# Start-up reordering of a graph-layer plus expert-FFN kernel: input load order, aliased staging of weights, first tiles peeled out of the engine loops, and a moved exponential

A Trainium2 kernel in raw Bass, reviewed for correctness before it was run.

## The reference

~~~python
import numpy as np
import jax
import jax.numpy as jnp
def _softmax(x, axis=-1):
    return jax.nn.softmax(x, axis=axis)
def _gelu(x):
    return jax.nn.gelu(x, approximate=True)
def _silu(x):
    return jax.nn.silu(x)
def _sigmoid(x):
    return jax.nn.sigmoid(x)
def _layernorm(x, axis=-1, eps=1e-05):
    m = jnp.mean(x, axis=axis, keepdims=True)
    v = jnp.var(x, axis=axis, keepdims=True)
    return (x - m) / jnp.sqrt(v + eps)
def _scatter_add(tgt, idx, src, axis=0):
    return tgt.at[idx].add(src)
def _segment_sum(src, seg, n):
    return jax.ops.segment_sum(src, seg, n)
kernel_name = 'mk_adj_ffn_d1_adj_r2_a2baca'
def setup_inputs(seed: int=0):
    np.random.seed(seed)
    _w = jnp.asarray
    def _rec_inputs():
        import jax
        import jax.numpy as jnp
        _gk = jax.random.key(seed)
        x = -0.0002928 + 1 * jax.random.normal(jax.random.fold_in(_gk, 1), (3327, 256), jnp.float32)
        _a = jax.random.bernoulli(jax.random.fold_in(_gk, 2), 0.00240457, (3327, 3327))
        adj = _a.astype(jnp.int32)
        return (x, adj)
    x, adj = _rec_inputs()
    def _L0_gnn_setup():
        import jax, jax.numpy as jnp
        import numpy as np
        N, D_IN, D_OUT = (4096, 256, 256)
        key = jax.random.key(seed)
        ks = jax.random.split(key, 8)
        scale_in = 1.0 / np.sqrt(D_IN)
        scale_cat = 1.0 / np.sqrt(2 * D_OUT)
        return {'x': jax.random.normal(ks[0], (N, D_IN), dtype=jnp.float32), 'adj': jax.random.randint(ks[1], (N, N), 0, 2, dtype=jnp.int32), 'W_self': jax.random.uniform(ks[2], (D_IN, D_OUT), jnp.float32, -scale_in, scale_in), 'b_self': jax.random.uniform(ks[3], (D_OUT,), jnp.float32, -scale_in, scale_in), 'W_nb': jax.random.uniform(ks[4], (D_IN, D_OUT), jnp.float32, -scale_in, scale_in), 'b_nb': jax.random.uniform(ks[5], (D_OUT,), jnp.float32, -scale_in, scale_in), 'W_comb': jax.random.uniform(ks[6], (2 * D_OUT, D_OUT), jnp.float32, -scale_cat, scale_cat), 'b_comb': jax.random.uniform(ks[7], (D_OUT,), jnp.float32, -scale_cat, scale_cat)}
    _L0_gnn_all = _L0_gnn_setup()
    _L0_gnn_in = {k: v for k, v in _L0_gnn_all.items() if k in ('W_self', 'b_self', 'W_nb', 'b_nb', 'W_comb', 'b_comb')}
    del _L0_gnn_all
    def _L0_ffn_setup():
        import jax, jax.numpy as jnp
        import numpy as np
        N_DIM = 256
        HEADS = 8
        NUM_EXPERTS = 32768
        NUM_KEYS = 128
        DIM_KEY = 128
        TOPK = 16
        SCALE = 0.02
        key = jax.random.key(seed)
        k0, k1, k2, k3, k4 = jax.random.split(key, 5)
        x = jax.random.normal(k0, (1, 1024, N_DIM), dtype=jnp.float32)
        W_q = jax.random.normal(k1, (N_DIM, 2 * HEADS * DIM_KEY), dtype=jnp.float32) * SCALE
        keys = jax.random.normal(k2, (HEADS, NUM_KEYS, 2, DIM_KEY), dtype=jnp.float32) * SCALE
        down_embed = jax.random.normal(k3, (NUM_EXPERTS, N_DIM), dtype=jnp.float32) * SCALE
        up_embed = jax.random.normal(k4, (NUM_EXPERTS, N_DIM), dtype=jnp.float32) * SCALE
        return {'x': x, 'W_q': W_q, 'keys': keys, 'down_embed': down_embed, 'up_embed': up_embed}
    _L0_ffn_all = _L0_ffn_setup()
    _L0_ffn_in = {k: v for k, v in _L0_ffn_all.items() if k in ('W_q', 'keys', 'down_embed', 'up_embed')}
    del _L0_ffn_all
    return {'x': x, 'adj': adj, 'L0_gnn_W_self': _L0_gnn_in['W_self'], 'L0_gnn_b_self': _L0_gnn_in['b_self'], 'L0_gnn_W_nb': _L0_gnn_in['W_nb'], 'L0_gnn_b_nb': _L0_gnn_in['b_nb'], 'L0_gnn_W_comb': _L0_gnn_in['W_comb'], 'L0_gnn_b_comb': _L0_gnn_in['b_comb'], 'L0_ffn_W_q': _L0_ffn_in['W_q'], 'L0_ffn_keys': _L0_ffn_in['keys'], 'L0_ffn_down_embed': _L0_ffn_in['down_embed'], 'L0_ffn_up_embed': _L0_ffn_in['up_embed']}
def reference(x, adj, L0_gnn_W_self, L0_gnn_b_self, L0_gnn_W_nb, L0_gnn_b_nb, L0_gnn_W_comb, L0_gnn_b_comb, L0_ffn_W_q, L0_ffn_keys, L0_ffn_down_embed, L0_ffn_up_embed):
    import jax
    import jax.numpy as jnp
    def _L0_gnn_ref(x, adj, W_self, b_self, W_nb, b_nb, W_comb, b_comb):
        import jax, jax.numpy as jnp
        import numpy as np
        N, D_IN, D_OUT = (4096, 256, 256)
        mask = (adj > 0).astype(x.dtype)
        deg = jnp.sum(mask, axis=1, keepdims=True)
        agg = mask @ x / jnp.maximum(deg, 1.0)
        self_f = x @ W_self + b_self
        nb_f = agg @ W_nb + b_nb
        combined = jnp.concatenate([self_f, nb_f], axis=-1)
        out = combined @ W_comb + b_comb
        return jax.nn.relu(out)
    def _L0_ffn_ref(x, W_q, keys, down_embed, up_embed):
        import jax, jax.numpy as jnp
        import numpy as np
        N_DIM = 256
        HEADS = 8
        NUM_EXPERTS = 32768
        NUM_KEYS = 128
        DIM_KEY = 128
        TOPK = 16
        SCALE = 0.02
        b, n, d = x.shape
        q = (x @ W_q).reshape(b, n, 2, HEADS, DIM_KEY).transpose(2, 0, 1, 3, 4)
        sim = jnp.einsum('pbnhd,hkpd->pbnhk', q, keys)
        sx, ix = jax.lax.top_k(sim[0], TOPK)
        sy, iy = jax.lax.top_k(sim[1], TOPK)
        all_scores = (sx[..., :, None] + sy[..., None, :]).reshape(b, n, HEADS, TOPK * TOPK)
        scores, pk_idx = jax.lax.top_k(all_scores, TOPK)
        w_down = down_embed[pk_idx]
        w_up = up_embed[pk_idx]
        h = jnp.einsum('bnd,bnhkd->bnhk', x, w_down)
        h = jax.nn.gelu(h, approximate=False)
        h = jax.nn.softmax(scores, axis=-1) * h
        return jnp.einsum('bnhk,bnhkd->bnd', h, w_up)
    x = x + _L0_gnn_ref(_layernorm(x, axis=-1), adj, L0_gnn_W_self, L0_gnn_b_self, L0_gnn_W_nb, L0_gnn_b_nb, L0_gnn_W_comb, L0_gnn_b_comb)
    x = x + _L0_ffn_ref(_layernorm(x, axis=-1)[None], L0_ffn_W_q, L0_ffn_keys, L0_ffn_down_embed, L0_ffn_up_embed)[0]
    return x
_drawn_inputs = setup_inputs
def setup_inputs(seed=0):
    import zlib
    import numpy as np
    out = dict(_drawn_inputs(seed))
    spreads = {}
    factors = {'L0_gnn_b_self': 6.226,
     'L0_gnn_b_nb': 5.268,
     'L0_gnn_b_comb': 3.171,
     'L0_ffn_W_q': 8.0,
     'L0_ffn_keys': 8.0,
     'L0_ffn_down_embed': 8.0,
     'L0_ffn_up_embed': 8.0}
    for name, (base, spread) in spreads.items():
        noise = np.random.default_rng([zlib.crc32(name.encode()), seed]).standard_normal(out[name].shape)
        drawn = base * np.exp(spread * noise) if base else spread * noise
        out[name] = jnp.asarray(drawn.astype(out[name].dtype))
    for name, factor in factors.items():
        out[name] = (out[name] * factor).astype(out[name].dtype)
    return out
~~~

## The kernel before

This version passed the check below.

~~~python
from contextlib import ExitStack
import numpy as np
import concourse.bass as bass
from concourse import mybir
from concourse.alu_op_type import AluOpType as ALU
ACT = mybir.ActivationFunctionType
AX = mybir.AxisListType
F32, F16, BF16, I32 = mybir.dt.float32, mybir.dt.float16, mybir.dt.bfloat16, mybir.dt.int32
P = 128
D = 256
KD = D // P
HEADS, KEYS, TOPK = 8, 128, 16
EPS = 1e-5
UP = 2048.0
TAKEN = -(2.0 ** 127)
RECTS = [(0, 1, 16), (1, 1, 8), (2, 2, 5), (4, 4, 3), (8, 8, 1)]
SLOTS = [(i0 + a) * TOPK + b for i0, ni, nj in RECTS for a in range(ni) for b in range(nj)]
S = len(SLOTS)
assert all(i * TOPK + j in SLOTS for i in range(TOPK) for j in range(TOPK) if (i + 1) * (j + 1) <= TOPK)
def graph_and_experts(nc, x, adj_t, wself_t, wnb_t, wcomb, bcols, bcomb, wq_t, keys_t, down_t, up, out):
    N = x.shape[0]
    T = (N + P - 1) // P
    LAST = N - (T - 1) * P
    CA = 20
    PH = 2 * HEADS
    assert T % 2 == 0
    GROUPS = [(T * g // 4, T * (g + 1) // 4) for g in range(4)]
    with ExitStack() as ctx:
        def sb(name, shape, dt=F32):
            return ctx.enter_context(nc.sbuf_tensor(name, shape, dt))
        def psum(name, shape, dt=F32):
            return ctx.enter_context(nc.psum_tensor(name, shape, dt))
        def sem(name):
            return ctx.enter_context(nc.semaphore(name))
        xs = sb("xs", [P, T, D])
        hi = sb("hi", [P, T, D + 2], F16)
        lo = sb("lo", [P, T, D], F16)
        x1 = sb("x1", [P, T, D])
        wsim = sb("wsim", [P, KD, PH * KEYS])
        wab = sb("wab", [P, 4, D])
        cpart = sb("cpart", [1, 3, D], BF16)
        cbias = sb("cbias", [3, D], BF16)
        up_rows = sb("up_rows", [3, P], BF16)
        down_sb = sb("down_sb", [P, KD, S])
        up_sb = sb("up_sb", [S, D])
        ident = sb("ident", [P, P])
        neg_half = sb("neg_half", [P, T])
        eps = sb("eps", [P, T])
        minus_one = sb("minus_one", [P, 1])
        gelu_all = sb("gelu_all", [P, T, S])
        wn_in = sb("wn_in", [P, KD, D])
        b_in = sb("b_in", [P, 4])
        bc_in = sb("bc_in", [1, D])
        x1_flat = x1[:].rearrange("p t d -> p (t d)")
        wq_in = x1_flat[:, 0:PH * D].rearrange("p (q d) -> p q d", q=PH)
        keys_in = x1_flat[:, PH * D:PH * (D + KEYS)].rearrange("p (q k) -> p q k", q=PH)
        ws_in = x1_flat[:, PH * (D + KEYS):PH * (D + KEYS) + KD * D].rearrange("p (k d) -> p k d", k=KD)
        wc_in = gelu_all[:].rearrange("p t s -> p (t s)")[:, 0:4 * D].rearrange("p (k d) -> p k d", k=4)
        st6 = sb("st6", [P, T, 6])
        mv = sb("mv", [P, T, 2])
        rs0 = sb("rs0", [P, T])
        rs1 = sb("rs1", [P, T])
        rs2 = sb("rs2", [P, T])
        raw = sb("raw", [P, 2, T, P], I32)
        inv = sb("inv", [P, CA, P], BF16)
        mask = sb("mask", [P, 2, T, P], F16)
        deg1 = sb("deg1", [P, 2])
        rdeg = sb("rdeg", [P, 2])
        aggn = sb("aggn", [P, D])
        xs_cur = sb("xs_cur", [P, 2, D])
        x_cur = sb("x_cur", [P, 2, D])
        lhs4 = sb("lhs4", [P, 4, P])
        r1 = sb("r1", [P, D])
        st6b = sb("st6b", [P, 6])
        mvb = sb("mvb", [P, 2])
        veps = sb("veps", [P, 1])
        rstd = sb("rstd", [P, 1])
        x2 = sb("x2", [P, D])
        x2t = sb("x2t", [P, KD, P])
        sim_sb = sb("sim_sb", [P, 2, PH, KEYS])
        cvec = sim_sb[0:1, 0, 0:6].rearrange("p (n a) k -> p n (a k)", n=3)
        hpair = sb("hpair", [P, 2, S])
        rest = sb("rest", [P, 4, KEYS])
        s16 = sb("s16", [P, 2, 2, HEADS, TOPK])
        cand = sb("cand", [P, 2, HEADS, S])
        top = sb("top", [P, HEADS, TOPK])
        drop = sb("drop", [P, HEADS, TOPK])
        e16 = sb("e16", [P, HEADS, TOPK])
        taken = sb("taken", [P, HEADS, S])
        rem1 = sb("rem1", [P, HEADS, S])
        rem2 = sb("rem2", [P, HEADS, S])
        below = sb("below", [P, HEADS, S])
        e1 = sb("e1", [P, HEADS, S])
        sel = sb("sel", [P, HEADS, S])
        zsum = sb("zsum", [P, HEADS])
        zrec = sb("zrec", [P, HEADS])
        prob = sb("prob", [P, HEADS, S])
        half4, half2 = sel[:, 0:4], sel[:, 4:6]
        coef = sb("coef", [P, S])
        w = sb("w", [P, S])
        wt = sb("wt", [S, P])
        up_keep = sb("up_keep", [P, D])
        out_sb = sb("out_sb", [P, 2, D])
        agg_ps = [psum(f"agg_ps{b}", [P, 512]) for b in range(2)]
        tp_ps = psum("tp_ps", [P, 4, P])
        ob_bank = psum("ob_bank", [P, 512])
        ob_ps = ob_bank[:, 0:D]
        sim_ps = [psum(f"sim_ps{b}", [P, 4, KEYS]) for b in range(2)]
        tp2_ps = psum("tp2_ps", [P, 512])
        up_ps = psum("up_ps", [P, 512])
        h_ps, wt_ps = tp2_ps[:, D:D + S], up_ps[0:S, D:D + P]
        x_in = [sem(f"x_in{g}") for g in range(len(GROUPS))]
        fold_in, small_in, expert_in = sem("fold_in"), sem("small_in"), sem("expert_in")
        filled, ident_ready, zeroed = sem("filled"), sem("ident_ready"), sem("zeroed")
        stat_steps, stats_x, rstd_x = sem("stat_steps"), sem("stats_x"), sem("rstd_x")
        scale_x, xs_ready, hi_ready, lo_ready = sem("scale_x"), sem("xs_ready"), sem("hi_ready"), sem("lo_ready")
        lo_last = sem("lo_last")
        folded, fold_kept, cvec_ready, bias_in = sem("folded"), sem("fold_kept"), sem("cvec_ready"), sem("bias_in")
        raw_loaded, xs_loaded, x_loaded, stored = (
            [sem(f"{n}_{e}") for e in ("even", "odd")] for n in ("raw_loaded", "xs_loaded", "x_loaded", "stored"))
        inv_ready, mask_act, mask_rest = sem("inv_ready"), sem("mask_act"), sem("mask_rest")
        agg_done, deg_step, rdeg_ready, aggn_ready = sem("agg_done"), sem("deg_step"), sem("rdeg_ready"), sem("aggn_ready")
        tp_done, lhs_ready, ob_done, r1_ready, x1_ready = (
            sem("tp_done"), sem("lhs_ready"), sem("ob_done"), sem("r1_ready"), sem("x1_ready"))
        st_step, mv_ready, veps_step, rstd_ready, x2_ready = (
            sem("st_step"), sem("mv_ready"), sem("veps_step"), sem("rstd_ready"), sem("x2_ready"))
        tp2_done, x2t_ready, sim_done, sim_ready, h_done, h_ready, gelu_ready = (
            sem("tp2_done"), sem("x2t_ready"), sem("sim_done"), sem("sim_ready"), sem("h_done"), sem("h_ready"),
            sem("gelu_ready"))
        ranked, cand_ready, below_ready, e1_ready, top_ready, drop_ready, e16_ready, taken_ready, z_step, zrec_ready = (
            sem("ranked"), sem("cand_ready"), sem("below_ready"), sem("e1_ready"), sem("top_ready"),
            sem("drop_ready"), sem("e16_ready"), sem("taken_ready"), sem("z_step"), sem("zrec_ready"))
        up_kept = sem("up_kept")
        steps = [sem("steps_even"), sem("steps_odd")]
        pool_step, w_ready, wt_done, wt_ready, up_done, out_ready = (
            sem("pool_step"), sem("w_ready"), sem("wt_done"), sem("wt_ready"), sem("up_done"), sem("out_ready"))
        apart_dve, apart_act, apart_pool, apart_pe = sem("apart_dve"), sem("apart_act"), sem("apart_pool"), sem("apart_pe")
        def wait_apart(eng, s, value, own):
            eng.wait_ge(s, value)
            eng.sem_inc(own, 1)
        def tiles_loop(eng, first, last, offsets, step):
            lo_i = 2 - min(offsets) + (-min(offsets)) % 2
            n2 = (T - 1 - max(offsets) - lo_i + 1) // 2
            for i in range(first, lo_i):
                step(i, i % 2, lambda off, i=i: 0 <= i + off < T)
            with eng.Fori(lo_i // 2, lo_i // 2 + n2) as pair:
                step(pair * 2, 0, lambda off: True)
                step(pair * 2 + 1, 1, lambda off: True)
            for i in range(lo_i + 2 * n2, last + 1):
                step(i, i % 2, lambda off, i=i: 0 <= i + off < T)
        def loads(t, b):
            return 8 * (t - b) + 16
        def at_least(eng, s, value):
            if type(value) is not int or value > 0:
                eng.wait_ge(s, value)
        block = ctx.enter_context(nc.Block())
        @block.sync
        def _(sp):
            for g, (t0, t1) in enumerate(GROUPS[:-1]):
                sp.dma_start(xs[:, t0:t1, :], x[t0 * P:t1 * P, :].rearrange("(t p) d -> p t d", p=P)).then_inc(x_in[g], 16)
            t0 = GROUPS[-1][0]
            sp.dma_start(xs[:, t0:T - 1, :],
                         x[t0 * P:(T - 1) * P, :].rearrange("(t p) d -> p t d", p=P)).then_inc(x_in[-1], 16)
            sp.wait_ge(zeroed, 1)
            sp.dma_start(xs[0:LAST, T - 1, :], x[(T - 1) * P:N, :]).then_inc(x_in[-1], 16)
            def load_small():
                sp.dma_start(wc_in, wcomb.rearrange("(c p) d -> p c d", p=P)).then_inc(small_in, 16)
                sp.dma_start(wn_in[:], wnb_t.rearrange("(c p) d -> p c d", p=P)).then_inc(small_in, 16)
                sp.dma_start(ws_in, wself_t.rearrange("(c p) d -> p c d", p=P)).then_inc(small_in, 16)
                sp.dma_start(b_in[:], bcols).then_inc(small_in, 16)
                sp.dma_start(bc_in[:], bcomb).then_inc(small_in, 16)
            def spread_bias():
                sp.wait_ge(cvec_ready, 6)
                sp.dma_start(cbias[:], cpart[:]).then_inc(bias_in, 16)
            def load_raw(t, b):
                at_least(sp, inv_ready, t - 1)
                at_least(sp, mask_rest, t - 1)
                sp.dma_start(raw[:, b], adj_t[bass.ds(t, 1)].rearrange("o p c i -> (o p) c i")).then_inc(raw_loaded[b], 16)
            def load_cur(t, b):
                if type(t) is int and t == 0:
                    sp.wait_ge(xs_ready, T)
                at_least(sp, tp_done, t - 1)
                at_least(sp, x1_ready, t - 1)
                sp.dma_start(xs_cur[:, b], xs[:, bass.ds(t, 1), :].rearrange("p o d -> p (o d)")).then_inc(xs_loaded[b], 16)
                rows = LAST if type(t) is int and t == T - 1 else P
                sp.dma_start(x_cur[0:rows, b], x[bass.ds(t * P, rows), :]).then_inc(x_loaded[b], 16)
            def store(t, b):
                sp.wait_ge(out_ready, t + 1)
                rows = LAST if type(t) is int and t == T - 1 else P
                sp.dma_start(out[bass.ds(t * P, rows), :], out_sb[0:rows, b]).then_inc(stored[b], 16)
            def step(i, b, live):
                if live(5):
                    load_raw(i + 5, 1 - b)
                if type(i) is int and i == -5:
                    load_small()
                    sp.dma_start(wq_in, wq_t).then_inc(fold_in, 16)
                    sp.dma_start(keys_in, keys_t).then_inc(fold_in, 16)
                    sp.dma_start(down_sb[:], down_t.rearrange("(c p) s -> p c s", p=P)).then_inc(expert_in, 16)
                    sp.dma_start(up_sb[:], up).then_inc(expert_in, 16)
                if type(i) is int and i == -4:
                    spread_bias()
                if live(3):
                    load_cur(i + 3, 1 - b)
                if live(-4):
                    store(i - 4, b)
            tiles_loop(sp, -5, T + 3, (-4, 5), step)
            for b in range(2):
                sp.wait_ge(stored[b], 8 * T)
        @block.gpsimd
        def _(pool):
            pool.memset(ident[:], 0.0).then_inc(filled, 1)
            pool.memset(neg_half[:], -0.5).then_inc(filled, 1)
            pool.memset(eps[:], EPS).then_inc(filled, 1)
            pool.memset(up_rows[:], UP).then_inc(filled, 1)
            pool.memset(hi[:, :, D:D + 2], 1.0).then_inc(filled, 1)
            pool.memset(x_cur[:], 0.0).then_inc(filled, 1)
            pool.wait_ge(filled, 6)
            pool.affine_select(out=ident[:], in_=ident[:], compare_op=ALU.not_equal, fill=1.0, base=0,
                               pattern=[[-1, P]], channel_multiplier=1).then_inc(ident_ready, 1)
            def rstd_of_x(g):
                r = slice(*GROUPS[g])
                pool.wait_ge(stats_x, GROUPS[g][1])
                pool.tensor_tensor(rs0[:, r], mv[:, r, 1], eps[:, r], ALU.add).then_inc(rstd_x, 1)
                pool.wait_ge(rstd_x, 2 * g + 1)
                pool.tensor_tensor(rs1[:, r], rs0[:, r], neg_half[:, r], ALU.pow).then_inc(rstd_x, 1)
            def low_of_x(g):
                r = slice(*GROUPS[g])
                pool.wait_ge(hi_ready, g + 1)
                pool.tensor_tensor(lo[:, r], xs[:, r], hi[:, r, 0:D], ALU.subtract).then_inc(lo_ready, 1)
            def pairs(t, b):
                wait_apart(pool, ranked, 4 * t + 4, apart_pool)
                slot = 0
                for i0, ni, nj in RECTS:
                    o = cand[:, b, :, slot:slot + ni * nj].rearrange("p h (i j) -> p h i j", j=nj)
                    sx = s16[:, b, 0, :, i0:i0 + ni].rearrange("p h (i o) -> p h i o", o=1)
                    sy = s16[:, b, 1, :, 0:nj].rearrange("p h (o j) -> p h o j", o=1)
                    last = pool.tensor_tensor(o, sx.to_broadcast([P, HEADS, ni, nj]),
                                              sy.to_broadcast([P, HEADS, ni, nj]), ALU.add)
                    slot += ni * nj
                last.then_inc(cand_ready, 1)
            def fall(t, b):
                at_least(pool, e1_ready, t)
                wait_apart(pool, cand_ready, t + 1, apart_pool)
                pool.tensor_tensor(below[:], cand[:, b], cand[:, b, :, 0:1].to_broadcast([P, HEADS, S]),
                                   ALU.subtract).then_inc(below_ready, 1)
            def fall_top(t):
                at_least(pool, e16_ready, t)
                wait_apart(pool, top_ready, t + 1, apart_pool)
                pool.tensor_tensor(drop[:], top[:], top[:, :, 0:1].to_broadcast([P, HEADS, TOPK]),
                                   ALU.subtract).then_inc(drop_ready, 1)
            def weigh(t):
                def chain(n):
                    wait_apart(pool, pool_step, 5 * t + n, apart_pool)
                pool.wait_ge(e1_ready, t + 1)
                wait_apart(pool, taken_ready, t + 1, apart_pool)
                pool.tensor_tensor(sel[:], e1[:], taken[:], ALU.mult).then_inc(pool_step, 1)
                chain(1)
                wait_apart(pool, zrec_ready, t + 1, apart_pool)
                pool.tensor_tensor(prob[:], sel[:],
                                   zrec[:].rearrange("p (h o) -> p h o", o=1).to_broadcast([P, HEADS, S]),
                                   ALU.mult).then_inc(pool_step, 1)
            def sum_heads(t):
                def chain(n):
                    wait_apart(pool, pool_step, 5 * t + n, apart_pool)
                chain(2)
                pool.tensor_tensor(half4, prob[:, 0:4], prob[:, 4:8], ALU.add).then_inc(pool_step, 1)
                chain(3)
                pool.tensor_tensor(half2, half4[:, 0:2], half4[:, 2:4], ALU.add).then_inc(pool_step, 1)
                chain(4)
                pool.tensor_tensor(coef[:], half2[:, 0], half2[:, 1], ALU.add).then_inc(pool_step, 1)
                chain(5)
            def scale_by_gelu(t, b):
                at_least(pool, wt_done, t)
                wait_apart(pool, gelu_ready, t + 2 - b, apart_pool)
                pool.tensor_tensor(w[:], coef[:], gelu_all[:, bass.ds(t, 1), :].rearrange("p o s -> p (o s)"),
                                   ALU.mult).then_inc(w_ready, 1)
            def residual(t, b):
                wait_apart(pool, r1_ready, t + 1, apart_pool)
                wait_apart(pool, x_loaded[b], loads(t, b), apart_pool)
                pool.tensor_tensor(x1[:, bass.ds(t, 1), :].rearrange("p o d -> p (o d)"), r1[:], x_cur[:, b],
                                   ALU.add).then_inc(x1_ready, 1)
            def rstd_of(t):
                wait_apart(pool, mv_ready, t + 1, apart_pool)
                pool.tensor_tensor(veps[:], mvb[:, 1:2], eps[:, 0:1], ALU.add).then_inc(veps_step, 1)
                wait_apart(pool, veps_step, t + 1, apart_pool)
                pool.tensor_tensor(rstd[:], veps[:], neg_half[:, 0:1], ALU.pow).then_inc(rstd_ready, 1)
            def finish(t, b):
                if type(t) is not int or t > 1:
                    pool.wait_ge(stored[b], loads(t, b) - 16)
                wait_apart(pool, up_kept, t + 1, apart_pool)
                pool.tensor_tensor(out_sb[:, b], up_keep[:], x1[:, bass.ds(t, 1), :].rearrange("p o d -> p (o d)"),
                                   ALU.add).then_inc(out_ready, 1)
            def mask_part(t, b):
                wait_apart(pool, raw_loaded[b], loads(t, b), apart_pool)
                if type(t) is not int or t > 1:
                    wait_apart(pool, agg_done, t - 1, apart_pool)
                pool.tensor_scalar(mask[:, b, CA:T], raw[:, b, CA:T], 1.0, 0.0, ALU.min,
                                   ALU.max).then_inc(mask_rest, 1)
            def step(i, b, live):
                if live(-2):
                    fall_top(i - 2)
                if live(-1):
                    pairs(i - 1, 1 - b)
                if live(2):
                    residual(i + 2, b)
                if live(-2):
                    weigh(i - 2)
                if live(2):
                    rstd_of(i + 2)
                if live(-2):
                    sum_heads(i - 2)
                    scale_by_gelu(i - 2, b)
                if live(-3):
                    finish(i - 3, 1 - b)
                if live(-1):
                    fall(i - 1, 1 - b)
                if live(4):
                    mask_part(i + 4, b)
            rstd_of_x(0)
            rstd_of_x(1)
            low_of_x(0)
            rstd_of_x(2)
            low_of_x(1)
            rstd_of_x(3)
            low_of_x(2)
            tiles_loop(pool, -2, T + 2, (-3, 4), step)
        @block.scalar
        def _(act):
            def keep_wab():
                act.wait_ge(folded, 1)
                act.copy(wab[:, 0:2], tp_ps[:].rearrange("p (a b) k -> p a (b k)", a=2)).then_inc(fold_kept, 1)
                act.wait_ge(folded, 2)
                act.copy(wab[:, 2:4], tp2_ps[:].rearrange("p (a d) -> p a d", a=2)).then_inc(fold_kept, 1)
            def keep_wsim(n):
                act.wait_ge(folded, 4 + n)
                act.copy(wsim[:, n % 2, (n // 2) * 512:(n // 2 + 1) * 512],
                         sim_ps[n % 2][:].rearrange("p a k -> p (a k)")).then_inc(fold_kept, 1)
            def high_of_x(g):
                r = slice(*GROUPS[g])
                act.wait_ge(xs_ready, GROUPS[g][1])
                act.copy(hi[:, r, 0:D], xs[:, r]).then_inc(hi_ready, 1)
            def mask_inv(t, b):
                act.wait_ge(raw_loaded[b], loads(t, b))
                at_least(act, mask_act, t)
                act.activation(inv[:], raw[:, b, 0:CA], ACT.Relu, bias=1.0, scale=-1.0).then_inc(inv_ready, 1)
            def mask_of(t, b):
                act.wait_ge(inv_ready, t + 1)
                at_least(act, agg_done, t - 1)
                act.activation(mask[:, b, 0:CA], inv[:], ACT.Relu, bias=1.0, scale=-1.0).then_inc(mask_act, 1)
            def mean(t, b):
                act.wait_ge(rdeg_ready, t + 1)
                act.activation(aggn[:], agg_ps[b][:, 0:D], ACT.Copy, scale=rdeg[:, b:b + 1]).then_inc(aggn_ready, 1)
            def keep_lhs(t):
                act.wait_ge(tp_done, t + 1)
                act.copy(lhs4[:], tp_ps[:]).then_inc(lhs_ready, 1)
            def relu(t):
                act.wait_ge(ob_done, t + 1)
                at_least(act, x1_ready, t)
                act.activation(r1[:], ob_ps, ACT.Relu, scale=1.0 / UP).then_inc(r1_ready, 1)
            def keep_x2t(t):
                act.wait_ge(tp2_done, t + 1)
                act.copy(x2t[:].rearrange("p k n -> p (k n)"), tp2_ps[:, 0:D]).then_inc(x2t_ready, 1)
            def keep_sim(t, b, g):
                act.wait_ge(sim_done, 4 * t + g + 1)
                at_least(act, ranked, 4 * t - 4)
                act.copy(sim_sb[:, b, 4 * g:4 * g + 4], sim_ps[g % 2][:]).then_inc(sim_ready, 1)
            def keep_h(t, b):
                if b == 0:
                    at_least(act, gelu_ready, t)
                act.wait_ge(h_done, t + 1)
                act.copy(hpair[:, b], h_ps).then_inc(h_ready, 1)
            def gelu_two(t):
                wait_apart(act, h_ready, t + 2, apart_act)
                act.activation(gelu_all[:, bass.ds(t, 2), :], hpair[:], ACT.Gelu).then_inc(gelu_ready, 2)
            def exp(t):
                act.wait_ge(below_ready, t + 1)
                at_least(act, pool_step, 5 * t - 4)
                act.activation(e1[:], below[:], ACT.Exp).then_inc(e1_ready, 1)
            def exp_top(t):
                act.wait_ge(drop_ready, t + 1)
                at_least(act, z_step, t)
                act.activation(e16[:], drop[:], ACT.Exp).then_inc(e16_ready, 1)
            def mark(t):
                act.wait_ge(top_ready, t + 1)
                at_least(act, pool_step, 5 * t - 4)
                act.activation(taken[:], rem2[:], ACT.Relu, bias=minus_one[:], scale=2.0 / TAKEN).then_inc(taken_ready, 1)
            def keep_up(t):
                act.wait_ge(up_done, t + 1)
                at_least(act, out_ready, t)
                act.copy(up_keep[:], up_ps[:, 0:D]).then_inc(up_kept, 1)
            def keep_wt(t):
                act.wait_ge(wt_done, t + 1)
                act.copy(wt[:], wt_ps).then_inc(wt_ready, 1)
            def step(i, b, live):
                if live(-2):
                    exp_top(i - 2)
                if live(2):
                    mean(i + 2, b)
                if live(1):
                    keep_sim(i + 1, 1 - b, 0)
                if live(2):
                    keep_lhs(i + 2)
                if live(-3):
                    keep_up(i - 3)
                if live(-2):
                    mark(i - 2)
                if live(1):
                    keep_sim(i + 1, 1 - b, 1)
                if b and live(0):
                    gelu_two(i - 1)
                if live(2):
                    relu(i + 2)
                if live(1):
                    keep_sim(i + 1, 1 - b, 2)
                    keep_sim(i + 1, 1 - b, 3)
                    keep_h(i + 1, 1 - b)
                if type(i) is int and i == -2:
                    for n in range(4, 8):
                        keep_wsim(n)
                masking = live(4)
                if masking:
                    mask_inv(i + 4, b)
                if live(2):
                    keep_x2t(i + 2)
                if masking:
                    mask_of(i + 4, b)
                if live(-2):
                    keep_wt(i - 2)
                if live(-1):
                    exp(i - 1)
            high_of_x(0)
            high_of_x(1)
            mask_inv(0, 0)
            mask_of(0, 0)
            high_of_x(2)
            high_of_x(3)
            keep_wab()
            mask_inv(1, 1)
            mask_of(1, 1)
            for n in range(4):
                keep_wsim(n)
            tiles_loop(act, -2, T + 2, (-3, 4), step)
        @block.vector
        def _(dve):
            dve.memset(xs[:, T - 1, :], 0.0).then_inc(zeroed, 1)
            dve.memset(minus_one[:], -1.0).then_inc(zeroed, 1)
            def stats_of_x(g):
                t0, t1 = GROUPS[g]
                dve.wait_ge(x_in[g], 32 if t1 == T else 16)
                for t in range(t0, t1):
                    dve.bn_stats(st6[:, t], xs[:, t]).then_inc(stat_steps, 1)
                for t in range(t0, t1):
                    dve.wait_ge(stat_steps, t + 1)
                    dve.bn_aggr(mv[:, t], st6[:, t]).then_inc(stats_x, 1)
            def normalise_x(g):
                t0, t1 = GROUPS[g]
                dve.wait_ge(rstd_x, 2 * g + 2)
                dve.tensor_scalar(rs2[:, t0:t1], rs1[:, t0:t1], UP, None, ALU.mult).then_inc(scale_x, 1)
                dve.wait_ge(scale_x, g + 1)
                for t in range(t0, t1):
                    dve.tensor_scalar(xs[:, t], xs[:, t], mv[:, t, 0:1], rs2[:, t:t + 1], ALU.subtract,
                                      ALU.mult).then_inc(xs_ready, 1)
            stats_of_x(0)
            stats_of_x(1)
            normalise_x(0)
            stats_of_x(2)
            normalise_x(1)
            stats_of_x(3)
            for t in range(2):
                dve.wait_ge(raw_loaded[t], 16)
                dve.tensor_scalar(mask[:, t, CA:T], raw[:, t, CA:T], 1.0, 0.0, ALU.min, ALU.max).then_inc(mask_rest, 1)
                normalise_x(2 + t)
            dve.wait_ge(folded, 3)
            dve.wait_ge(small_in, 80)
            dve.tensor_tensor(cvec[:, 0], up_ps[0:1, 0:D], bc_in[:], ALU.add).then_inc(cvec_ready, 1)
            for n in range(3):
                dve.wait_ge(cvec_ready, 2 * n + 1)
                dve.tensor_copy(cpart[:, n], cvec[:, n]).then_inc(cvec_ready, 1)
                if n < 2:
                    dve.wait_ge(cvec_ready, 2 * n + 2)
                    dve.tensor_tensor(cvec[:, n + 1], cvec[:, n], cpart[:, n], ALU.subtract).then_inc(cvec_ready, 1)
            r = slice(*GROUPS[3])
            dve.wait_ge(hi_ready, 4)
            dve.tensor_tensor(lo[:, r], xs[:, r], hi[:, r, 0:D], ALU.subtract).then_inc(lo_last, 1)
            def degree(t, b):
                dve.wait_ge(agg_done, t + 1)
                dve.tensor_scalar(deg1[:, b:b + 1], agg_ps[b][:, D:D + 1], 1.0, None, ALU.max).then_inc(deg_step, 1)
                dve.wait_ge(deg_step, t + 1)
                dve.reciprocal(rdeg[:, b:b + 1], deg1[:, b:b + 1]).then_inc(rdeg_ready, 1)
            count = [0, 0]
            def signal(ins, b):
                count[b] += 1
                ins.then_inc(steps[b], 1)
                return count[b]
            def rank(t, b, sb_, g):
                wait_apart(dve, sim_ready, 4 * t + g + 1, apart_dve)
                if type(t) is not int or t > 1:
                    wait_apart(dve, cand_ready, t - 1, apart_dve)
                rows = range(4 * g, 4 * g + 4)
                best = [s16[:, b, q // HEADS, q % HEADS] for q in rows]
                done = [signal(dve.max(best[k][:, 0:8], sim_sb[:, b, q]), sb_) for k, q in enumerate(rows)]
                for k, q in enumerate(rows):
                    dve.wait_ge(steps[sb_], done[k])
                    done[k] = signal(dve.match_replace(rest[:, k], best[k][:, 0:8], sim_sb[:, b, q], TAKEN), sb_)
                for k in range(4):
                    dve.wait_ge(steps[sb_], done[k])
                    last = dve.max(best[k][:, 8:16], rest[:, k])
                    if k < 3:
                        signal(last, sb_)
                last.then_inc(ranked, 1)
            def take(t, b, sb_, h0):
                hs = range(h0, h0 + 4)
                if h0 == 0:
                    wait_apart(dve, cand_ready, t + 1, apart_dve)
                    if type(t) is not int or t > 0:
                        wait_apart(dve, drop_ready, t, apart_dve)
                        wait_apart(dve, taken_ready, t, apart_dve)
                n = {h: signal(dve.max(top[:, h, 0:8], cand[:, b, h]), sb_) for h in hs}
                for h in hs:
                    dve.wait_ge(steps[sb_], n[h])
                    n[h] = signal(dve.match_replace(rem1[:, h], top[:, h, 0:8], cand[:, b, h], TAKEN), sb_)
                for h in hs:
                    dve.wait_ge(steps[sb_], n[h])
                    n[h] = signal(dve.max(top[:, h, 8:16], rem1[:, h]), sb_)
                for h in hs:
                    dve.wait_ge(steps[sb_], n[h])
                    last = dve.match_replace(rem2[:, h], top[:, h, 8:16], rem1[:, h], TAKEN)
                    if h < HEADS - 1:
                        signal(last, sb_)
                if h0 + 4 == HEADS:
                    last.then_inc(top_ready, 1)
            def norm(t):
                dve.wait_ge(e16_ready, t + 1)
                dve.tensor_reduce(zsum[:], e16[:], AX.X, ALU.add).then_inc(z_step, 1)
                dve.wait_ge(z_step, t + 1)
                at_least(dve, pool_step, 5 * t - 3)
                dve.reciprocal(zrec[:], zsum[:]).then_inc(zrec_ready, 1)
            def stats(t):
                wait_apart(dve, x1_ready, t + 1, apart_dve)
                dve.bn_stats(st6b[:], x1[:, bass.ds(t, 1), :].rearrange("p o d -> p (o d)")).then_inc(st_step, 1)
                wait_apart(dve, st_step, t + 1, apart_dve)
                dve.bn_aggr(mvb[:], st6b[:]).then_inc(mv_ready, 1)
            def normalise(t):
                dve.wait_ge(rstd_ready, t + 1)
                at_least(dve, tp2_done, t)
                dve.tensor_scalar(x2[:], x1[:, bass.ds(t, 1), :].rearrange("p o d -> p (o d)"), mvb[:, 0:1], rstd[:],
                                  ALU.subtract, ALU.mult).then_inc(x2_ready, 1)
            def step(i, b, live):
                if count[1 - b]:
                    dve.wait_ge(steps[1 - b], count[1 - b])
                    dve.sem_clear(steps[1 - b])
                count[1 - b] = 0
                count[b] = 0
                if live(2):
                    degree(i + 2, b)
                if live(0):
                    rank(i, b, b, 0)
                if live(-2):
                    norm(i - 2)
                if live(0):
                    rank(i, b, b, 1)
                    rank(i, b, b, 2)
                if live(2):
                    stats(i + 2)
                if live(0):
                    rank(i, b, b, 3)
                if live(2):
                    normalise(i + 2)
                if live(-1):
                    take(i - 1, 1 - b, b, 0)
                    take(i - 1, 1 - b, b, 4)
            tiles_loop(dve, -2, T + 1, (-2, 2), step)
        @block.tensor
        def _(pe):
            pe.wait_ge(small_in, 80)
            for dst, src, c0 in ((tp_ps[:].rearrange("p (a b) k -> p a (b k)", a=2), wn_in, 2),
                                 (tp2_ps[:].rearrange("p (a d) -> p a d", a=2), ws_in, 0)):
                for m in range(KD):
                    for k in range(KD):
                        mm = pe.matmul(dst[:, m], src[:, k, m * P:(m + 1) * P], wc_in[:, c0 + k], start=(k == 0),
                                       stop=(k == KD - 1))
                mm.then_inc(folded, 1)
            for c in range(4):
                mm = pe.matmul(up_ps[0:1, 0:D], b_in[:, c:c + 1], wc_in[:, c], start=(c == 0), stop=(c == 3))
            mm.then_inc(folded, 1)
            def fold_sim(n):
                if n == 0:
                    pe.wait_ge(fold_in, 32)
                if n > 1:
                    pe.wait_ge(fold_kept, n + 1)
                for a in range(4):
                    q = 4 * (n // 2) + a
                    mm = pe.matmul(sim_ps[n % 2][:, a], wq_in[:, q, (n % 2) * P:(n % 2 + 1) * P], keys_in[:, q],
                                   start=True, stop=True)
                mm.then_inc(folded, 1)
            def aggregate(t, b, c0, c1):
                if c0 == 0:
                    pe.wait_ge(mask_act, t + 1)
                    pe.wait_ge(mask_rest, t + 1)
                    at_least(pe, aggn_ready, t - 1)
                for c in range(c0, c1):
                    if type(t) is int and t == 0:
                        for g in range(len(GROUPS)):
                            if c == GROUPS[g][0]:
                                pe.wait_ge(hi_ready, g + 1)
                                if g < 3:
                                    pe.wait_ge(lo_ready, g + 1)
                                else:
                                    pe.wait_ge(lo_last, 1)
                    if c > 0:
                        pe.matmul(agg_ps[b][:, 0:D], mask[:, b, c], lo[:, c], start=False, stop=False)
                    mm = pe.matmul(agg_ps[b][:, 0:D + 1], mask[:, b, c], hi[:, c, 0:D + 1], start=(c == 0),
                                   stop=(c == T - 1))
                    if c == 0:
                        pe.matmul(agg_ps[b][:, 0:D], mask[:, b, c], lo[:, c], start=False, stop=False)
                return mm
            def turn(t, b):
                pe.wait_ge(aggn_ready, t + 1)
                pe.wait_ge(xs_loaded[b], loads(t, b))
                at_least(pe, lhs_ready, t)
                for k in range(KD):
                    pe.transpose(tp_ps[:, k], aggn[:, k * P:(k + 1) * P], ident[:])
                for k in range(KD):
                    mm = pe.transpose(tp_ps[:, KD + k], xs_cur[:, b, k * P:(k + 1) * P], ident[:])
                mm.then_inc(tp_done, 1)
            def combine(t):
                pe.wait_ge(lhs_ready, t + 1)
                at_least(pe, r1_ready, t)
                pe.matmul(ob_ps, up_rows[:], cbias[:], start=True, stop=False)
                for q in range(4):
                    mm = pe.matmul(ob_ps, lhs4[:, q], wab[:, q], start=False, stop=(q == 3))
                mm.then_inc(ob_done, 1)
            def turn_x2(t):
                pe.wait_ge(x2_ready, t + 1)
                at_least(pe, h_ready, t)
                for k in range(KD):
                    mm = pe.transpose(tp2_ps[:, k * P:(k + 1) * P], x2[:, k * P:(k + 1) * P], ident[:])
                mm.then_inc(tp2_done, 1)
            def similar(t, gs):
                if 0 in gs:
                    pe.wait_ge(x2t_ready, t + 1)
                if type(t) is int and t == 0:
                    pe.wait_ge(fold_kept, 10)
                for g in gs:
                    at_least(pe, sim_ready, 4 * t + g - 1)
                    for k in range(KD):
                        mm = pe.matmul(sim_ps[g % 2][:].rearrange("p a k -> p (a k)"), x2t[:, k],
                                       wsim[:, k, g * 512:(g + 1) * 512], start=(k == 0), stop=(k == KD - 1))
                    mm.then_inc(sim_done, 1)
            def descend(t):
                for k in range(KD):
                    mm = pe.matmul(h_ps, x2t[:, k], down_sb[:, k], start=(k == 0), stop=(k == KD - 1))
                mm.then_inc(h_done, 1)
            def turn_w(t):
                at_least(pe, out_ready, t)
                wait_apart(pe, w_ready, t + 1, apart_pe)
                pe.transpose(wt_ps, w[:], ident[:]).then_inc(wt_done, 1)
            def ascend(t):
                pe.wait_ge(wt_ready, t + 1)
                pe.matmul(up_ps[:, 0:D], wt[:], up_sb[:], start=True, stop=True).then_inc(up_done, 1)
            def step(i, b, live):
                if live(1):
                    similar(i + 1, (0,))
                if live(2):
                    turn(i + 2, b)
                if live(-3):
                    ascend(i - 3)
                if live(1):
                    similar(i + 1, (1,))
                if live(2):
                    combine(i + 2)
                if live(1):
                    similar(i + 1, (2, 3))
                    descend(i + 1)
                if type(i) is int and i == -2:
                    for n in range(4, 8):
                        fold_sim(n)
                if live(3):
                    aggregate(i + 3, 1 - b, 0, 13)
                if live(2):
                    turn_x2(i + 2)
                if live(3):
                    aggregate(i + 3, 1 - b, 13, T).then_inc(agg_done, 1)
                if live(-2):
                    turn_w(i - 2)
            pe.wait_ge(ident_ready, 1)
            aggregate(0, 0, 0, GROUPS[3][0])
            for n in range(4):
                fold_sim(n)
            aggregate(0, 0, GROUPS[3][0], T).then_inc(agg_done, 1)
            pe.wait_ge(fold_kept, 2)
            pe.wait_ge(bias_in, 16)
            pe.wait_ge(expert_in, 32)
            tiles_loop(pe, -2, T + 2, (-3, 3), step)
def kernel(x, adj, L0_gnn_W_self, L0_gnn_b_self, L0_gnn_W_nb, L0_gnn_b_nb, L0_gnn_W_comb, L0_gnn_b_comb,
           L0_ffn_W_q, L0_ffn_keys, L0_ffn_down_embed, L0_ffn_up_embed):
    import numpy as _np
    import concourse.bacc as _bacc
    from concourse import mybir as _mybir
    from concourse.bass_utils import run_bass_kernel_spmd as _run
    x, adj = _np.asarray(x), _np.asarray(adj)
    n = x.shape[0]
    tiles = -(-n // P)
    square = _np.zeros((tiles * P, tiles * P), adj.dtype)
    square[:n, :n] = adj
    adj_t = square.reshape(tiles, P, tiles, P).transpose(0, 3, 2, 1)
    wq_t = _np.asarray(L0_ffn_W_q).T.reshape(2 * HEADS, P, D).transpose(1, 0, 2)
    keys_t = _np.asarray(L0_ffn_keys).transpose(3, 2, 0, 1).reshape(P, 2 * HEADS, KEYS)
    b_self, b_nb = _np.asarray(L0_gnn_b_self), _np.asarray(L0_gnn_b_nb)
    bcols = _np.concatenate([b_self, b_nb]).reshape(4, P).T
    given = {
        "x": x,
        "adj_t": adj_t,
        "wself_t": _np.asarray(L0_gnn_W_self).T,
        "wnb_t": _np.asarray(L0_gnn_W_nb).T,
        "wcomb": _np.asarray(L0_gnn_W_comb),
        "bcols": bcols,
        "bcomb": _np.asarray(L0_gnn_b_comb).reshape(1, D),
        "wq_t": wq_t,
        "keys_t": keys_t,
        "down_t": _np.asarray(L0_ffn_down_embed)[SLOTS].T,
        "up": _np.asarray(L0_ffn_up_embed)[SLOTS],
    }
    nc = _bacc.Bacc("TRN2", target_bir_lowering=False, num_devices=1)
    arrays, args = {}, []
    for name, a in given.items():
        a = _np.ascontiguousarray(a)
        arrays[f"in_{name}"] = a
        args.append(nc.dram_tensor(f"in_{name}", a.shape, _mybir.dt.from_np(a.dtype), kind="ExternalInput").ap())
    out = nc.dram_tensor("out_x", (n, D), _mybir.dt.float32, kind="ExternalOutput").ap()
    graph_and_experts(nc, *args, out)
    r = _run(nc, [arrays], core_ids=[0])
    return r.results[0]["out_x"]
~~~

## The change

The change shortens the start of the pipeline. Small weights are loaded between the x groups, and tile 0's aggregation, combine and transpose, together with tile 1's aggregation, move ahead of the folding of the query and key weights. The staging areas inside `x1` are reordered so that the self-weights, consumed first, lie under tiles 0 and 1. In the steady state ScalarE takes the mean first and runs `exp` for a tile at the start of the following step, beside `exp_top`.

~~~diff
--- before.py
+++ after.py
@@ -51,11 +51,11 @@
         wn_in = sb("wn_in", [P, KD, D])
         b_in = sb("b_in", [P, 4])
         bc_in = sb("bc_in", [1, D])
         x1_flat = x1[:].rearrange("p t d -> p (t d)")
-        wq_in = x1_flat[:, 0:PH * D].rearrange("p (q d) -> p q d", q=PH)
-        keys_in = x1_flat[:, PH * D:PH * (D + KEYS)].rearrange("p (q k) -> p q k", q=PH)
-        ws_in = x1_flat[:, PH * (D + KEYS):PH * (D + KEYS) + KD * D].rearrange("p (k d) -> p k d", k=KD)
+        ws_in = x1_flat[:, 0:KD * D].rearrange("p (k d) -> p k d", k=KD)
+        wq_in = x1_flat[:, KD * D:(KD + PH) * D].rearrange("p (q d) -> p q d", q=PH)
+        keys_in = x1_flat[:, (KD + PH) * D:(KD + PH) * D + PH * KEYS].rearrange("p (q k) -> p q k", q=PH)
         wc_in = gelu_all[:].rearrange("p t s -> p (t s)")[:, 0:4 * D].rearrange("p (k d) -> p k d", k=4)
         st6 = sb("st6", [P, T, 6])
         mv = sb("mv", [P, T, 2])
         rs0 = sb("rs0", [P, T])
@@ -155,15 +155,18 @@
                 eng.wait_ge(s, value)
         block = ctx.enter_context(nc.Block())
         @block.sync
         def _(sp):
-            for g, (t0, t1) in enumerate(GROUPS[:-1]):
-                sp.dma_start(xs[:, t0:t1, :], x[t0 * P:t1 * P, :].rearrange("(t p) d -> p t d", p=P)).then_inc(x_in[g], 16)
-            t0 = GROUPS[-1][0]
-            sp.dma_start(xs[:, t0:T - 1, :],
-                         x[t0 * P:(T - 1) * P, :].rearrange("(t p) d -> p t d", p=P)).then_inc(x_in[-1], 16)
-            sp.wait_ge(zeroed, 1)
-            sp.dma_start(xs[0:LAST, T - 1, :], x[(T - 1) * P:N, :]).then_inc(x_in[-1], 16)
+            def load_x(g):
+                t0, t1 = GROUPS[g]
+                if t1 < T:
+                    sp.dma_start(xs[:, t0:t1, :],
+                                 x[t0 * P:t1 * P, :].rearrange("(t p) d -> p t d", p=P)).then_inc(x_in[g], 16)
+                    return
+                sp.dma_start(xs[:, t0:T - 1, :],
+                             x[t0 * P:(T - 1) * P, :].rearrange("(t p) d -> p t d", p=P)).then_inc(x_in[g], 16)
+                sp.wait_ge(zeroed, 1)
+                sp.dma_start(xs[0:LAST, T - 1, :], x[(T - 1) * P:N, :]).then_inc(x_in[g], 16)
             def load_small():
                 sp.dma_start(wc_in, wcomb.rearrange("(c p) d -> p c d", p=P)).then_inc(small_in, 16)
                 sp.dma_start(wn_in[:], wnb_t.rearrange("(c p) d -> p c d", p=P)).then_inc(small_in, 16)
                 sp.dma_start(ws_in, wself_t.rearrange("(c p) d -> p c d", p=P)).then_inc(small_in, 16)
@@ -190,21 +193,26 @@
                 sp.dma_start(out[bass.ds(t * P, rows), :], out_sb[0:rows, b]).then_inc(stored[b], 16)
             def step(i, b, live):
                 if live(5):
                     load_raw(i + 5, 1 - b)
-                if type(i) is int and i == -5:
-                    load_small()
-                    sp.dma_start(wq_in, wq_t).then_inc(fold_in, 16)
-                    sp.dma_start(keys_in, keys_t).then_inc(fold_in, 16)
-                    sp.dma_start(down_sb[:], down_t.rearrange("(c p) s -> p c s", p=P)).then_inc(expert_in, 16)
-                    sp.dma_start(up_sb[:], up).then_inc(expert_in, 16)
-                if type(i) is int and i == -4:
-                    spread_bias()
-                if live(3):
+                if live(3) and not (type(i) is int and i == -3):
                     load_cur(i + 3, 1 - b)
                 if live(-4):
                     store(i - 4, b)
-            tiles_loop(sp, -5, T + 3, (-4, 5), step)
+            load_x(0)
+            load_x(1)
+            load_small()
+            load_x(2)
+            load_x(3)
+            load_raw(0, 0)
+            load_raw(1, 1)
+            sp.dma_start(wq_in, wq_t).then_inc(fold_in, 16)
+            sp.dma_start(keys_in, keys_t).then_inc(fold_in, 16)
+            sp.dma_start(down_sb[:], down_t.rearrange("(c p) s -> p c s", p=P)).then_inc(expert_in, 16)
+            sp.dma_start(up_sb[:], up).then_inc(expert_in, 16)
+            spread_bias()
+            load_cur(0, 0)
+            tiles_loop(sp, -3, T + 3, (-4, 5), step)
             for b in range(2):
                 sp.wait_ge(stored[b], 8 * T)
         @block.gpsimd
         def _(pool):
@@ -391,12 +399,13 @@
             def keep_wt(t):
                 act.wait_ge(wt_done, t + 1)
                 act.copy(wt[:], wt_ps).then_inc(wt_ready, 1)
             def step(i, b, live):
+                if live(2):
+                    mean(i + 2, b)
                 if live(-2):
                     exp_top(i - 2)
-                if live(2):
-                    mean(i + 2, b)
+                    exp(i - 2)
                 if live(1):
                     keep_sim(i + 1, 1 - b, 0)
                 if live(2):
                     keep_lhs(i + 2)
@@ -413,11 +422,8 @@
                 if live(1):
                     keep_sim(i + 1, 1 - b, 2)
                     keep_sim(i + 1, 1 - b, 3)
                     keep_h(i + 1, 1 - b)
-                if type(i) is int and i == -2:
-                    for n in range(4, 8):
-                        keep_wsim(n)
                 masking = live(4)
                 if masking:
                     mask_inv(i + 4, b)
                 if live(2):
@@ -425,26 +431,33 @@
                 if masking:
                     mask_of(i + 4, b)
                 if live(-2):
                     keep_wt(i - 2)
-                if live(-1):
-                    exp(i - 1)
             high_of_x(0)
+            keep_wab()
             high_of_x(1)
             mask_inv(0, 0)
             mask_of(0, 0)
             high_of_x(2)
             high_of_x(3)
-            keep_wab()
             mask_inv(1, 1)
             mask_of(1, 1)
-            for n in range(4):
+            mean(0, 0)
+            keep_lhs(0)
+            relu(0)
+            for n in range(PH // 2):
                 keep_wsim(n)
-            tiles_loop(act, -2, T + 2, (-3, 4), step)
+            keep_x2t(0)
+            mask_inv(2, 0)
+            mask_of(2, 0)
+            tiles_loop(act, -1, T + 2, (-3, 4), step)
         @block.vector
         def _(dve):
             dve.memset(xs[:, T - 1, :], 0.0).then_inc(zeroed, 1)
             dve.memset(minus_one[:], -1.0).then_inc(zeroed, 1)
+            def mask_part(t):
+                dve.wait_ge(raw_loaded[t], 16)
+                dve.tensor_scalar(mask[:, t, CA:T], raw[:, t, CA:T], 1.0, 0.0, ALU.min, ALU.max).then_inc(mask_rest, 1)
             def stats_of_x(g):
                 t0, t1 = GROUPS[g]
                 dve.wait_ge(x_in[g], 32 if t1 == T else 16)
                 for t in range(t0, t1):
@@ -465,12 +478,15 @@
             normalise_x(0)
             stats_of_x(2)
             normalise_x(1)
             stats_of_x(3)
-            for t in range(2):
-                dve.wait_ge(raw_loaded[t], 16)
-                dve.tensor_scalar(mask[:, t, CA:T], raw[:, t, CA:T], 1.0, 0.0, ALU.min, ALU.max).then_inc(mask_rest, 1)
-                normalise_x(2 + t)
+            normalise_x(2)
+            mask_part(0)
+            normalise_x(3)
+            r = slice(*GROUPS[3])
+            dve.wait_ge(hi_ready, 4)
+            dve.tensor_tensor(lo[:, r], xs[:, r], hi[:, r, 0:D], ALU.subtract).then_inc(lo_last, 1)
+            mask_part(1)
             dve.wait_ge(folded, 3)
             dve.wait_ge(small_in, 80)
             dve.tensor_tensor(cvec[:, 0], up_ps[0:1, 0:D], bc_in[:], ALU.add).then_inc(cvec_ready, 1)
             for n in range(3):
@@ -478,11 +494,8 @@
                 dve.tensor_copy(cpart[:, n], cvec[:, n]).then_inc(cvec_ready, 1)
                 if n < 2:
                     dve.wait_ge(cvec_ready, 2 * n + 2)
                     dve.tensor_tensor(cvec[:, n + 1], cvec[:, n], cpart[:, n], ALU.subtract).then_inc(cvec_ready, 1)
-            r = slice(*GROUPS[3])
-            dve.wait_ge(hi_ready, 4)
-            dve.tensor_tensor(lo[:, r], xs[:, r], hi[:, r, 0:D], ALU.subtract).then_inc(lo_last, 1)
             def degree(t, b):
                 dve.wait_ge(agg_done, t + 1)
                 dve.tensor_scalar(deg1[:, b:b + 1], agg_ps[b][:, D:D + 1], 1.0, None, ALU.max).then_inc(deg_step, 1)
                 dve.wait_ge(deg_step, t + 1)
@@ -671,11 +684,8 @@
                     combine(i + 2)
                 if live(1):
                     similar(i + 1, (2, 3))
                     descend(i + 1)
-                if type(i) is int and i == -2:
-                    for n in range(4, 8):
-                        fold_sim(n)
                 if live(3):
                     aggregate(i + 3, 1 - b, 0, 13)
                 if live(2):
                     turn_x2(i + 2)
@@ -683,16 +693,23 @@
                     aggregate(i + 3, 1 - b, 13, T).then_inc(agg_done, 1)
                 if live(-2):
                     turn_w(i - 2)
             pe.wait_ge(ident_ready, 1)
-            aggregate(0, 0, 0, GROUPS[3][0])
+            aggregate(0, 0, 0, T).then_inc(agg_done, 1)
+            aggregate(1, 1, 0, 9)
+            pe.wait_ge(fold_kept, 2)
+            turn(0, 0)
+            aggregate(1, 1, 9, 18)
+            pe.wait_ge(bias_in, 16)
+            combine(0)
+            aggregate(1, 1, 18, T).then_inc(agg_done, 1)
             for n in range(4):
                 fold_sim(n)
-            aggregate(0, 0, GROUPS[3][0], T).then_inc(agg_done, 1)
-            pe.wait_ge(fold_kept, 2)
-            pe.wait_ge(bias_in, 16)
+            turn_x2(0)
+            for n in range(4, 8):
+                fold_sim(n)
             pe.wait_ge(expert_in, 32)
-            tiles_loop(pe, -2, T + 2, (-3, 3), step)
+            tiles_loop(pe, -1, T + 2, (-3, 3), step)
 def kernel(x, adj, L0_gnn_W_self, L0_gnn_b_self, L0_gnn_W_nb, L0_gnn_b_nb, L0_gnn_W_comb, L0_gnn_b_comb,
            L0_ffn_W_q, L0_ffn_keys, L0_ffn_down_embed, L0_ffn_up_embed):
     import numpy as _np
     import concourse.bacc as _bacc
~~~

## The check

The check is the build for the chip, then a run in the instruction-level simulator with its race detector on. The run must end, and the outputs must be finite and agree with the reference within bounds. The ways it can end:

A. it passes
B. a data race: two accesses to the same memory (SBUF, PSUM or DRAM) that nothing orders, a PSUM bank conflict among them
C. a semaphore race: a wait that different increments can meet, or an increment or clear that is not ordered with a wait and can change what the wait sees
D. deadlock or hang: instructions wait on each other for ever, whether the build finds the cycle, the simulator stops, or the run times out
E. NaN or inf turns up in an output or on the way
F. wrong values: finite, but they differ from the reference by more than the check allows
G. a read of memory that was never written or still holds another tile's data, or an access out of bounds
H. the build refuses the kernel: no space, an operand or instruction that the hardware rules do not allow, or a check of the builder such as low-precision accumulation
I. the chip stops the program with an error

## The review, before the run

Numbers used: T = 26, LAST = 127, groups (0,6), (6,13), (13,19), (19,26), S = 54.

**Aliasing in `x1`, the riskiest edit.** `ws_in` takes floats 0:512 (tiles 0–1). `wq_in` takes 512:4608 (tiles 2–17) and `keys_in` 4608:6656 (tiles 18–25). T*D is 6656, so the fit is exact.
- In the worst order `residual(0)` now runs before `fold_sim(0)`, but it overwrites only `ws_in`. PE read that for `folded` 2, and `keep_wab` waits for it before `relu(0)` raises `r1_ready`.
- `residual(2)` is the first write over `wq_in`. It needs `combine(2)` in PE step 0, after all eight folds.

**Peeled tiles.**
- ScalarE's prologue performs `mean(0)`, `keep_lhs(0)`, `relu(0)`, eight `keep_wsim`, `keep_x2t(0)` and the mask of tile 2. That is exactly old step -2, so starting at -1 neither skips nor repeats work.
- PE's prologue covers aggregates 0 and 1, `turn(0)`, `combine(0)` and `turn_x2(0)`. Step -1 includes `similar(0)` and `aggregate(2)`.
- SP issues `load_raw(0)`, `load_raw(1)` and `load_cur(0)` by hand. Step -3 issues `load_raw(2, 0)` and suppresses the second `load_cur(0)`.

**Fold counts.** `fold_sim(n)` waits `fold_kept` ≥ n+1, which is two `wab` copies plus `keep_wsim(n-2)`. `keep_wsim(7)` waits `folded` 11 = 3 + 8. `similar(0)` waits 10 = 2 + 8.

**Start-up cycles.**
- SP blocks in `spread_bias` for `cvec_ready` 6. DVE gets there after `mask_part(1)`, whose load is already issued, and `folded` 3, which needs only `small_in`.
- ScalarE's early `keep_wab` needs only `small_in` 80, and SP waits for nothing before `load_small`.
- DVE's `lo_last` needs `hi_ready` 4. ScalarE reaches that after tile 0's mask, whose load is already issued.
- `turn(0)` needs `aggn_ready` 1 from `mean(0)`, which waits for `rdeg_ready` 1 from `degree(0)`, which follows `agg_done` 1, and `xs_loaded[0]` from `load_cur(0)`.
- `turn_x2(0)` needs `residual(0)`, `stats(0)`, `rstd_of(0)` and `normalise(0)`. None of these waits for `fold_sim(4..7)`. ScalarE waits in `keep_wsim(4)` meanwhile and is not needed.

**`mask_rest` has two incrementers.** `aggregate(0)` can now finish before DVE's `mask_part(1)`, so Pool's tile 2 increment might seem able to arrive second. Pool issues `residual(0)` first. That needs `combine(0)`, which follows `aggregate(1, 1, 0, 9)` and its `mask_rest` ≥ 2. Only DVE can have met that wait.

**Single buffers.**
- `aggn`: `agg_done` 2 is attached after `turn(0)`, so `mean(1)` cannot overwrite it early.
- `lhs4`: `turn(1)` follows `combine(0)`.
- `cvec` inside `sim_sb`: PE waits `bias_in` before any `similar`, so `keep_sim` is ordered after it.
- `xs` rows of group 3: `hi_ready` 4 implies `xs_ready` 26 before the moved `lo` subtraction.

**PSUM banks.** Tile 1's open group is alone in `agg_ps[1]`. The interleaved work uses `tp_ps` and `ob_bank`, and later the sim banks and `tp2_ps`. `fold_kept` ≥ 2 precedes the reuse of `tp_ps` and `tp2_ps`. The Trainium skill's PSUM page makes the accumulation bits local to a bank, so the interleaved starts cannot clear tile 1's sum.

**Moved `exp`.** `exp(t)` at ScalarE step t+2 needs `below_ready` t+1, from Pool step t+1, and `pool_step` ≥ 5t-4, from `weigh(t-1)`, also Pool step t+1. `weigh(t)` and the guard in `fall(t+1)` on `e1_ready` ≥ t+1 come in Pool step t+2. Pool step t+1 needs nothing from ScalarE later than step t+1, so no cycle forms. The last call, `exp(25)`, falls at i = 27, inside the range to 28.

**Numerics and shapes.** Arithmetic, dtypes and accumulation order per tile are unchanged. The padded last row is still zeroed before its load.

**Least trusted place.** The peeled prologue across PE, ScalarE and SP, where one missed wait would hang the run. Every wait in it traced to an earlier increment.

A 0.89, B 0.03, C 0.02, D 0.03, E 0.005, F 0.01, G 0.005, H 0.01, I 0.00

Forecast: A.

## The result

The version passed the check.

## An earlier try

An earlier version of this change failed with a data race:

~~~text
RaceCondition: Single-core race (core 0)
WRITE(x1) without proper synchronization with prior op READ(x1) which is PE instruction #126, but this WRITE is only synchronized with PE instructions through #109.
Prior Instruction I-3468 :  PE Matmult wait:S[fold_in]>=32 out=[dt.float32@sim_ps0_set:[[512, 128], [1, 128]]] in=[dt.float32@x1_set+4096:[[6656, 128], [1, 128]], dt.float32@x1_set:[[6656, 128], [1, 128]]] start_tensor_calc=True stop_tensor_calc=True tile_size=(128, 128) tile_position=(0, 0) 
Current Instruction I-297 :  PL TensorTensor out=[dt.float32@x1_set:[[6656, 128], [1, 256]]] in=[dt.float32@r1_set:[[256, 128], [1, 256]], dt.float32@x_cur_set:[[512, 128], [1, 256]]] op=AluOpType.add  update:S[x1_ready]++1
~~~

From that version to this one:

~~~diff
--- before.py
+++ after.py
@@ -52,9 +52,9 @@
         b_in = sb("b_in", [P, 4])
         bc_in = sb("bc_in", [1, D])
         x1_flat = x1[:].rearrange("p t d -> p (t d)")
-        wq_in = x1_flat[:, 0:PH * D].rearrange("p (q d) -> p q d", q=PH)
-        keys_in = x1_flat[:, PH * D:PH * (D + KEYS)].rearrange("p (q k) -> p q k", q=PH)
-        ws_in = x1_flat[:, PH * (D + KEYS):PH * (D + KEYS) + KD * D].rearrange("p (k d) -> p k d", k=KD)
+        ws_in = x1_flat[:, 0:KD * D].rearrange("p (k d) -> p k d", k=KD)
+        wq_in = x1_flat[:, KD * D:(KD + PH) * D].rearrange("p (q d) -> p q d", q=PH)
+        keys_in = x1_flat[:, (KD + PH) * D:(KD + PH) * D + PH * KEYS].rearrange("p (q k) -> p q k", q=PH)
         wc_in = gelu_all[:].rearrange("p t s -> p (t s)")[:, 0:4 * D].rearrange("p (k d) -> p k d", k=4)
         st6 = sb("st6", [P, T, 6])
         mv = sb("mv", [P, T, 2])
~~~

## Which parts matter

Each of these was run through the same check:

- the change without its part at lines 194 to 206 (from `if type(i) is int and i == -5:`) of the kernel before: deadlocked ("DeadlockException: Deadlock detected! / simulate(): machine quiescent with 36 timeline(s) still parked — deadlock: /   core 0 I-1088: parked on SemWait { wait: SyncWait { sync_type: semaphore, id: 114, ant_name: Some("xs_ready"), wait_mode: sem_ge_imm, wait_value: Some(6), wait_reg: None }, receive_overhead_ns: 8 }")
- the change without its part at lines 482 to 694 (from `r = slice(*GROUPS[3])`) of the kernel before: deadlocked ("DeadlockException: Deadlock detected! / simulate(): machine quiescent with 51 timeline(s) still parked — deadlock: /   core 0 I-1115: parked on SemWait { wait: SyncWait { sync_type: semaphore, id: 135, ant_name: Some("rdeg_ready"), wait_mode: sem_ge_imm, wait_value: Some(1), wait_reg: None }, receive_overhead_ns: 8 }")

## Why

**Staging areas inside `x1`.** PE now runs `combine(0)` before `fold_sim(0)`. From `combine(0)` the chain runs `ob_done`, `relu(0)`, `r1_ready`, and `residual(0)`, which writes `x1` floats 0:256. That chain orders the write behind PE only up to the last matmul of `combine(0)`.

The earlier try kept `wq_in` at offset 0, so the same write fell on bytes that `fold_sim(0)` reads, and nothing ordered it behind that read. The detector reported the write "only synchronized with PE instructions through #109", against a read at #126. Counting PE matmuls and transposes from the start gives 12 for the small folds and 52 for `aggregate(0)`. Then come 18, 4 for `turn(0)`, 18, and 5 for `combine(0)`, which ends at 109. `aggregate(1, 1, 18, T)` takes 16 more, so 126 is the first matmul of `fold_sim(0)`.

Only the three view lines differ between that version and this one. Now `ws_in = x1_flat[:, 0:KD * D]` lies under tiles 0 and 1. PE reads it in its first folds, ahead of `combine(0)` in program order. The first write over `wq_in` is `residual(2)`, which needs `combine(2)`, and PE issues that after all eight folds.

**Agreement of the two prologues.** ScalarE runs `mean(0, 0)`, `keep_lhs(0)` and `relu(0)` before `keep_wsim(0)`. `fold_sim(2)` on PE waits `fold_kept` 3, which `keep_wsim(0)` raises. PE must therefore finish `aggregate(0)` and `combine(0)` before `fold_sim(2)`, and the new prologue does.

The run without lines 482 to 694 restored the old PE order, in which `fold_sim(2)` precedes the `agg_done` increment of tile 0. ScalarE stood in `mean(0, 0)`, the only wait for `rdeg_ready` 1. `degree(0)` on DVE would raise it after `agg_done` 1. PE stood earlier than that increment, waiting for `keep_wsim(0)`, which is behind `mean(0, 0)`. The printed line shows the ScalarE wait; the PE end follows from the code.

**Input loads.** The run without lines 194 to 206 kept the definition of `load_x` but removed all its calls. No `x_in` increment came, DVE never normalised, and ScalarE stopped at `high_of_x(0)`, which waits `xs_ready` 6. This shows that definition and calls belong together. It says nothing about the order of the loads.

**Places held by the code alone.**
- `mask_rest` gets its first two increments from DVE and later ones from Pool. Pool issues `residual(0)` before `mask_part(2)`, and that needs `combine(0)`, which follows a PE wait for `mask_rest` 2.
- Tile 1's aggregation stays open across `turn(0)` and `combine(0)`. They write `tp_ps` and `ob_bank`, not `agg_ps[1]`.
- `cvec` lies in `sim_sb`. PE waits `bias_in` before any `similar`, so `keep_sim(0, 0, 0)` comes after DVE has finished with `cvec`.
- `exp(t)` moved to ScalarE step t+2. It waits `below_ready` t+1 from Pool step t+1, and `weigh(t)` waits for it in Pool step t+2.
- The guard `not (type(i) is int and i == -3)` stops a second `load_cur(0)`. Without it `xs_loaded[0]` and `x_loaded[0]` would run 16 ahead (not run).

**Not settled.** No run isolates the moved `exp`, the moved `lo` subtraction or the early `keep_wab`. The second left-out part mixes DVE and PE edits. No timing is shown, so whether start-up is shorter is open.

## On a chip

The semaphore order is in the code and does not depend on engine speed, but no chip run or timing is shown. The Trainium skill's ScalarE page says `exp` and its kin come from fitted tables that are not fp32-exact; this change does not touch that arithmetic.

## The review in hindsight

The forecast was right. The deciding step was "`residual(0)` now runs before `fold_sim(0)`, but it overwrites only `ws_in`", followed by placing the first write over `wq_in` at `residual(2)`. The earlier try shows that this was where the change could fail.

There are two flaws. The review counted `fold_kept` for `fold_sim(n)`, and it listed `keep_wsim` after `mean(0)` and `relu(0)` on ScalarE, but it never joined the two into the requirement that `combine(0)` precede `fold_sim(2)` on PE. That is the edge which turns into a deadlock when PE keeps its old order, so "Every wait in it traced to an earlier increment" claimed more than was written out.

"That is exactly old step -2" is also loose. `keep_wsim(0)` to `keep_wsim(3)` came from the old prologue, and `keep_x2t(0)` now precedes `mask_inv(2, 0)`.

## What to carry to other kernels

When work moves ahead of a phase that still reads staged inputs, find every buffer aliased onto those inputs and check that the write is ordered behind the last read, not merely behind some earlier instruction of the reading engine. Placing the input consumed first under the tiles written first can restore that order without a new wait. When prologues of several engines are peeled, write their orders side by side: a producer reordered on one engine and left in its old place on another can deadlock, although every count is right.
